# A change to a kernel

A Trainium2 kernel in Tile. Each change is traced through the code before it is run; then its result is given, and at the end why.

## The inputs

The reference program's inputs, by name, type and shape:

~~~text
L0_attn_a_x: float32 [16, 256, 128]
L0_attn_a_Wq: float32 [128, 128]
L0_attn_a_bq: float32 [128]
L0_attn_a_Wk: float32 [128, 128]
L0_attn_a_bk: float32 [128]
L0_attn_a_Wv: float32 [128, 128]
L0_attn_a_bv: float32 [128]
L0_attn_b_w_tor: float32 [128, 128]
L0_attn_b_b_tor: float32 [128]
L0_attn_b_in_proj_w: float32 [384, 128]
L0_attn_b_in_proj_b: float32 [384]
L0_attn_b_out_w: float32 [128, 128]
L0_attn_b_out_b: float32 [128]
L0_ffn_Wr: float32 [128, 8]
L0_ffn_Wg: float32 [8, 128, 512]
L0_ffn_Wu: float32 [8, 128, 512]
L0_ffn_Wd: float32 [8, 512, 128]
~~~

## The kernel

This version passes the check below.

~~~python
import math
from contextlib import ExitStack
import numpy as np
import concourse.bass as bass
import concourse.tile as tile
from concourse import mybir
from concourse._compat import with_exitstack
F32 = mybir.dt.float32
I32 = mybir.dt.int32
SP = mybir.EngineType.SP
SYNC = mybir.DependencyInfo(mybir.DependencyClass.Sync, mybir.DependencyReason.DATA)
AF = mybir.ActivationFunctionType
ALU = mybir.AluOpType
AX = mybir.AxisListType
PSUM = bass.MemoryType.PSUM
P = 128
S, T, C = 16, 256, 128
H, D = 16, 8
BS = 64
NE, HID = 8, 512
NHC = HID // P
NQ = T // BS
NG = S // 2
TQ = NG * P
CH = 512
NH = 2
QH = NQ // NH
GH = QH * NG
TH = GH * P
TOP = 2
TT = 256
NT = (TOP * TH + NE * (TT - 1)) // TT
NJ = TH // TT
RW = 132
EPS = 1e-5
SCALE = float(np.float32(1.0 / math.sqrt(D)))
RW_SCALE = 0.5 / math.sqrt(12)
NEG = -1e30
K_ID, K_HM, K_PM, K_M4, K_BIAS, K_DESC = 0, 128, 132, 148, 164, 196
K_ONE, K_TRI, K_STEP, K_LOW, K_NUM, K_END = 204, 332, 460, 468, 532, 564
B_Q, B_K, B_TOR, B_IQ, B_IK, B_IV = range(6)
def _constants():
    p = np.arange(P)[:, None]
    h = np.arange(H)[None, :]
    c = np.zeros((P, K_END), np.float32)
    c[:, K_ID : K_ID + P] = np.eye(P)
    c[:, K_HM : K_HM + 4] = (p // D) % 4 == np.arange(4)[None, :]
    c[:, K_PM : K_PM + H] = p // 64 == h % 2
    c[:, K_M4 : K_M4 + H] = p // 32 == h % 4
    eye = np.eye(S)
    band = eye + np.roll(eye, 1, axis=1) + np.roll(eye, -1, axis=1)
    pair = np.full((32, 32), NEG)
    pair[:S, :S] = band
    pair[S:, S:] = band
    c[:, K_BIAS : K_BIAS + 32] = np.tile(pair, (4, 1))
    c[:, K_DESC : K_DESC + NE] = NE - np.arange(NE)
    c[:, K_ONE : K_ONE + P] = 1.0
    c[:, K_TRI : K_TRI + P] = (p < np.arange(P)[None, :]) - 1.0
    c[:, K_STEP : K_STEP + NJ] = TT * np.arange(NJ)
    c[:, K_LOW : K_LOW + NE * NE] = np.tril(np.ones((NE, NE))).reshape(1, -1)
    c[:, K_NUM : K_NUM + NT] = np.arange(NT)
    return c
@with_exitstack
def hybrid_kernel(
    ctx: ExitStack,
    tc: tile.TileContext,
    x: bass.AP,
    wq: bass.AP,
    wk: bass.AP,
    wv: bass.AP,
    bv: bass.AP,
    w_tor_t: bass.AP,
    w_in_t: bass.AP,
    w_out_t: bass.AP,
    out_b: bass.AP,
    bias: bass.AP,
    consts: bass.AP,
    wr: bass.AP,
    wg: bass.AP,
    wu: bass.AP,
    wd: bass.AP,
    out: bass.AP,
):
    nc = tc.nc
    const = ctx.enter_context(tc.tile_pool(name="const", bufs=1))
    p1 = ctx.enter_context(tc.tile_pool(name="p1", bufs=1))
    p2 = ctx.enter_context(tc.tile_pool(name="p2", bufs=2))
    p3 = ctx.enter_context(tc.tile_pool(name="p3", bufs=3))
    dram = ctx.enter_context(tc.tile_pool(name="dram", bufs=1, space=bass.MemoryType.DRAM))
    ps_gu = ctx.enter_context(tc.tile_pool(name="ps_gu", bufs=3, space=PSUM))
    ps_acc = ctx.enter_context(tc.tile_pool(name="ps_acc", bufs=1, space=PSUM))
    ps_sc = ctx.enter_context(tc.tile_pool(name="ps_sc", bufs=2, space=PSUM))
    ps_mm = ctx.enter_context(tc.tile_pool(name="ps_mm", bufs=2, space=PSUM))
    xq = [const.tile([P, NG, C], F32, name=f"xq{q}") for q in range(NQ)]
    def load_x(q):
        for s2 in range(2):
            nc.sync.dma_start(
                out=xq[q][s2 * BS : (s2 + 1) * BS],
                in_=x.rearrange("(g s) t c -> s t g c", s=2)[s2, q * BS : (q + 1) * BS],
            )
    def load(name, src, shape, engine):
        t = const.tile(shape, F32, name=name)
        engine.dma_start(out=t, in_=src)
        return t
    load_x(0)
    k_sb = load("k_sb", consts, [P, K_END], nc.scalar)
    b_sb = load("b_sb", bias, [P, 6], nc.scalar)
    wq_sb = load("wq_sb", wq, [P, P], nc.scalar)
    wk_sb = load("wk_sb", wk, [P, P], nc.scalar)
    wv_sb = load("wv_sb", wv, [P, P], nc.scalar)
    bv_bc = load("bv_bc", bv.partition_broadcast(P), [P, C], nc.scalar)
    wr_sb = load("wr_sb", wr, [P, NE], nc.scalar)
    load_x(1)
    wt_sb = load("wt_sb", w_tor_t, [P, P], nc.sync)
    wi_sb = load("wi_sb", w_in_t, [P, 3 * P], nc.sync)
    wo_sb = load("wo_sb", w_out_t, [P, P], nc.sync)
    ob_bc = load("ob_bc", out_b.partition_broadcast(P), [P, C], nc.sync)
    load_x(2)
    load_x(3)
    ident = k_sb[:, K_ID : K_ID + P]
    head_masks = [k_sb[:, K_HM + j : K_HM + j + 1] for j in range(4)]
    pair_bias = k_sb[:, K_BIAS : K_BIAS + 32]
    desc = k_sb[:, K_DESC : K_DESC + NE]
    minus_half = const.tile([P, NG], F32, name="minus_half")
    nc.gpsimd.memset(minus_half, -0.5)
    def value_tiles(name, n, mask):
        tiles = [const.tile([P, n, H, D + 1], F32, name=f"{name}{i}") for i in range(2)]
        for t in tiles:
            for j in range(n):
                nc.gpsimd.tensor_copy(t[:, j, :, D], mask)
        return tiles
    mask_a = k_sb[:, K_PM : K_PM + H]
    mask_b = k_sb[:, K_M4 : K_M4 + H]
    va = value_tiles("va", 2, mask_a)
    vb = value_tiles("vb", 4, mask_b)
    ones = k_sb[:, K_ONE : K_ONE + P]
    tri = k_sb[:, K_TRI : K_TRI + P]
    step = k_sb[:, K_STEP : K_STEP + NJ]
    low = k_sb[:, K_LOW : K_LOW + NE * NE].rearrange("p (a b) -> p a b", b=NE)
    number = k_sb[0:1, K_NUM : K_NUM + NT]
    rows = [const.tile([P, GH, TOP, RW], F32, name=f"rows{i}") for i in range(1)]
    for t in rows:
        nc.gpsimd.memset(t[:, :, :, C + 1 : RW], 0.0)
    runs = [const.tile([P, NG + GH, NE], F32, name=f"runs{i}") for i in range(2)]
    for t in runs:
        nc.gpsimd.memset(t[:, 0:NG], 0.0)
    sorted_in = [dram.tile([NT * TT, RW], F32, name=f"sorted_in{i}") for i in range(NH)]
    sorted_out = [dram.tile([NT * TT, C], F32, name=f"sorted_out{i}") for i in range(NH)]
    zero = const.tile([P, RW], F32, name="zero")
    nc.gpsimd.memset(zero, 0.0)
    before, after = {}, {}
    for hf, t in enumerate(sorted_in):
        fill = nc.scalar.dma_start(
            out=t.rearrange("(n p) r -> p n r", p=P),
            in_=zero.unsqueeze(1).to_broadcast([P, NT * TT // P, RW]),
        )
        before[hf] = [fill.ins]
    def follow(ins, others):
        for other in others:
            tc.add_manual_dep(ins, other.name, SYNC, reason="rows by places read at run time")
    def psum(name):
        return ps_mm.tile([P, 512], F32, tag="mm", name=name)
    def layernorm_t(q, name, put, keep=None):
        stats = p2.tile([P, NG, 6], F32, tag="stats", name=f"st_{name}")
        mv = p2.tile([P, NG, 2], F32, tag="mv", name=f"mv_{name}")
        for g in range(NG):
            nc.vector.bn_stats(out=stats[:, g, :], in_=xq[q][:, g, :])
            nc.vector.bn_aggr(out=mv[:, g, :], in_=stats[:, g, :])
        veps = p2.tile([P, NG], F32, tag="veps", name=f"ve_{name}")
        nc.vector.tensor_scalar(veps, mv[:, :, 1], EPS, None, ALU.add)
        rstd = p2.tile([P, NG], F32, tag="rstd", name=f"rs_{name}")
        nc.gpsimd.tensor_tensor(rstd, veps, minus_half, ALU.pow)
        for half in range(2):
            if keep is None:
                ln = p2.tile([P, 4, C], F32, tag="ln", name=f"ln_{name}_{half}")
            pt = psum(f"lnp_{name}_{half}")
            for i in range(4):
                g = 4 * half + i
                lg = ln[:, i, :] if keep is None else keep(g)
                nc.vector.tensor_scalar(
                    lg, xq[q][:, g, :], mv[:, g, 0:1], rstd[:, g : g + 1],
                    ALU.subtract, ALU.mult,
                )
                nc.tensor.transpose(pt[:, i * P : (i + 1) * P], lg, ident)
            put(half, pt)
            yield
    def queries(qT, cols, src, w, col, name):
        pq = psum(f"q_{name}")
        nc.tensor.matmul(pq, lhsT=w, rhs=src, start=True, stop=True)
        nc.vector.tensor_scalar(
            qT[:, cols], pq, b_sb[:, col : col + 1], SCALE, ALU.add, ALU.mult
        )
    def keys(kx, cols, src, w, col, name):
        pk = psum(f"k_{name}")
        nc.tensor.matmul(pk, lhsT=w, rhs=src, start=True, stop=True)
        kT = p2.tile([P, CH], F32, tag="kT", name=f"kT_{name}")
        nc.scalar.activation(kT, pk, AF.Identity, bias=b_sb[:, col : col + 1])
        for j in range(4):
            nc.vector.tensor_scalar(kx[:, j, cols], kT, head_masks[j], None, ALU.mult)
    def copies(src, g, n, name):
        rep = p2.tile([P, 4, P], F32, tag="rep", name=f"rep_{name}")
        nc.gpsimd.tensor_copy(
            rep[:, 0:n, :].rearrange("p a (r k) -> p a r k", r=n),
            src[:, g * P : (g + 1) * P]
            .rearrange("p (a k) -> p a k", a=n)
            .unsqueeze(2)
            .to_broadcast([P, n, n, P // n]),
        )
        return rep
    def divided(o, name):
        o = o.rearrange("p (h d) -> p h d", d=D + 1)
        rec = p2.tile([P, H], F32, tag="rec", name=f"rec_{name}")
        nc.vector.reciprocal(rec, o[:, :, D])
        att = p2.tile([P, H, D], F32, tag="att", name=f"att_{name}")
        nc.vector.tensor_tensor(
            att, o[:, :, 0:D], rec.unsqueeze(2).to_broadcast([P, H, D]), ALU.mult
        )
        return att.rearrange("p h d -> p (h d)")
    def attention_a(q):
        lnT = p1.tile([P, TQ], F32, tag="lnT", name=f"lnA_{q}")
        qT = p1.tile([P, TQ], F32, tag="qT", name=f"qA_{q}")
        kx = p1.tile([P, 4, TQ], F32, tag="kx", name=f"kA_{q}")
        halves = [slice(0, CH), slice(CH, 2 * CH)]
        def put(half, pt):
            nc.scalar.copy(lnT[:, halves[half]], pt)
        yield from layernorm_t(q, f"A{q}", put)
        for cols in halves:
            n = f"A{q}_{cols.start}"
            queries(qT, cols, lnT[:, cols], wq_sb, B_Q, n)
            yield
            keys(kx, cols, lnT[:, cols], wk_sb, B_K, n)
            yield
        for g in range(NG):
            n = f"A{q}_{g}"
            blocks = [slice(g * P + b * BS, g * P + (b + 1) * BS) for b in range(2)]
            vt = va[g % 2]
            pv = psum(f"v_{n}")
            rep = copies(lnT, g, 2, n)
            for b in range(2):
                nc.tensor.matmul(
                    pv[:, b * P : (b + 1) * P], lhsT=rep[:, b], rhs=wv_sb,
                    start=True, stop=True,
                )
            nc.vector.tensor_tensor(
                vt[:, :, :, 0:D],
                pv[:, 0 : 2 * P].rearrange("p (b h d) -> p b h d", b=2, d=D),
                mask_a.unsqueeze(1).unsqueeze(3).to_broadcast([P, 2, H, D]),
                ALU.mult,
            )
            yield
            ex = p2.tile([P, H, BS], F32, tag="ex", name=f"ex_{n}")
            for r in range(4):
                rows = slice(32 * r, 32 * (r + 1))
                sc = ps_sc.tile([P, 512], F32, tag="sc", name=f"sc_{n}_{r}")
                for b in range(2):
                    nc.tensor.matmul(
                        sc[b * BS : (b + 1) * BS, 0 : 4 * BS],
                        lhsT=qT[rows, blocks[b]], rhs=kx[rows, :, blocks[b]],
                        start=True, stop=True,
                    )
                sc3 = sc[:, 0 : 4 * BS].rearrange("p (h k) -> p h k", k=BS)
                mx = p3.tile([P, 8], F32, tag="mx", name=f"mx_{n}_{r}")
                nc.vector.tensor_reduce(mx[:, 0:4], sc3, AX.X, ALU.max)
                nc.vector.tensor_tensor(
                    ex[:, 4 * r : 4 * r + 4, :], sc3,
                    mx[:, 0:4].unsqueeze(2).to_broadcast([P, 4, BS]), ALU.subtract,
                )
                if r % 2:
                    yield
            nc.scalar.activation(ex, ex, AF.Exp)
            eT = p2.tile([P, 8, P], F32, tag="eT", name=f"eT_{n}")
            for half in range(2):
                pt = psum(f"t_{n}_{half}")
                for i in range(4):
                    h = 8 * half + 2 * i
                    nc.tensor.transpose(
                        pt[:, i * P : (i + 1) * P],
                        ex[:, h : h + 2, :].rearrange("p h k -> p (h k)"), ident,
                    )
                nc.scalar.copy(
                    eT[:, 4 * half : 4 * half + 4, :].rearrange("p a b -> p (a b)"), pt
                )
                yield
            po = psum(f"o_{n}")
            for b in range(2):
                for i in range(8):
                    nc.tensor.matmul(
                        po[b * BS : (b + 1) * BS, i * 18 : (i + 1) * 18],
                        lhsT=eT[:, i, b * BS : (b + 1) * BS],
                        rhs=vt[:, b, 2 * i : 2 * i + 2, :].rearrange("p h d -> p (h d)"),
                        start=True, stop=True,
                    )
            att = divided(po[:, 0 : H * (D + 1)], n)
            nc.gpsimd.tensor_tensor(att, att, bv_bc, ALU.add)
            nc.gpsimd.tensor_tensor(xq[q][:, g, :], xq[q][:, g, :], att, ALU.add)
            yield
    def attention_b(q):
        lnT = p1.tile([P, BS, S], F32, tag="lnT", name=f"lnB_{q}")
        xt = p1.tile([P, TQ], F32, tag="xt", name=f"xt_{q}")
        qT = p1.tile([P, TQ], F32, tag="qT", name=f"qB_{q}")
        kx = p1.tile([P, 4, TQ], F32, tag="kx", name=f"kB_{q}")
        oT = p1.tile([P, S, BS], F32, tag="oT", name=f"oT_{q}")
        def put(half, pt):
            nc.scalar.copy(
                lnT.rearrange("c t s -> c s t")[:, 8 * half : 8 * half + 8, :],
                pt.rearrange("c (s t) -> c s t", t=BS),
            )
        yield from layernorm_t(q, f"B{q}", put)
        for g in range(NG):
            nc.gpsimd.tensor_tensor(xq[q][:, g, :], xq[q][:, g, :], ob_bc, ALU.add)
        ln_flat = lnT.rearrange("c t s -> c (t s)")
        for half in range(2):
            n = f"B{q}_{half}"
            cols = slice(half * CH, (half + 1) * CH)
            px = psum(f"xt_{n}")
            nc.tensor.matmul(px, lhsT=wt_sb, rhs=ln_flat[:, cols], start=True, stop=True)
            nc.scalar.activation(
                xt[:, cols], px, AF.Identity, bias=b_sb[:, B_TOR : B_TOR + 1]
            )
            yield
            queries(qT, cols, xt[:, cols], wi_sb[:, 0:P], B_IQ, n)
            yield
            keys(kx, cols, xt[:, cols], wi_sb[:, P : 2 * P], B_IK, n)
            yield
        for dg in range(NG // 2):
            for gg in range(2):
                g = 2 * dg + gg
                pv = psum(f"v_B{q}_{g}")
                rep = copies(xt, g, 4, f"B{q}_{g}")
                for j in range(4):
                    nc.tensor.matmul(
                        pv[:, j * P : (j + 1) * P], lhsT=rep[:, j],
                        rhs=wi_sb[:, 2 * P : 3 * P], start=True, stop=True,
                    )
                nc.vector.tensor_tensor(
                    vb[gg][:, :, :, 0:D],
                    pv.rearrange("p (j h d) -> p j h d", j=4, d=D),
                    mask_b.unsqueeze(1).unsqueeze(3).to_broadcast([P, 4, H, D]),
                    ALU.mult,
                )
                yield
            ex = p2.tile([P, 2, H, 32], F32, tag="ex", name=f"ex_B{q}_{dg}")
            for r in range(4):
                n = f"B{q}_{dg}_{r}"
                rows = slice(32 * r, 32 * (r + 1))
                sc = ps_sc.tile([P, 512], F32, tag="sc", name=f"sc_{n}")
                for gg in range(2):
                    for j in range(4):
                        c0 = (2 * dg + gg) * P + 32 * j
                        nc.tensor.matmul(
                            sc[32 * j : 32 * (j + 1), gg * P : (gg + 1) * P],
                            lhsT=qT[rows, c0 : c0 + 32], rhs=kx[rows, :, c0 : c0 + 32],
                            start=True, stop=True,
                        )
                sb = p2.tile([P, 8, 32], F32, tag="sb", name=f"sb_{n}")
                nc.vector.tensor_tensor(
                    sb, sc[:, 0 : 2 * P].rearrange("p (h k) -> p h k", k=32),
                    pair_bias.unsqueeze(1).to_broadcast([P, 8, 32]), ALU.add,
                )
                mx = p3.tile([P, 8], F32, tag="mx", name=f"mx_{n}")
                nc.vector.tensor_reduce(mx, sb, AX.X, ALU.max)
                nc.vector.tensor_tensor(
                    ex[:, :, 4 * r : 4 * r + 4, :],
                    sb.rearrange("p (g h) k -> p g h k", g=2),
                    mx.rearrange("p (g h) -> p g h", g=2)
                    .unsqueeze(3)
                    .to_broadcast([P, 2, 4, 32]),
                    ALU.subtract,
                )
                yield
            nc.scalar.activation(ex, ex, AF.Exp)
            for gg in range(2):
                g = 2 * dg + gg
                n = f"B{q}_{g}"
                pt = psum(f"t_{n}")
                for r in range(4):
                    nc.tensor.transpose(
                        pt[:, r * P : (r + 1) * P],
                        ex[:, gg, 4 * r : 4 * r + 4, :].rearrange("p h k -> p (h k)"),
                        ident,
                    )
                eT = p2.tile([P, 8, P], F32, tag="eT", name=f"eT_{n}")
                nc.scalar.copy(eT[:, 0:4, :].rearrange("p a b -> p (a b)"), pt)
                yield
                po = psum(f"o_{n}")
                for j in range(4):
                    for r in range(4):
                        nc.tensor.matmul(
                            po[32 * j : 32 * (j + 1), r * 36 : (r + 1) * 36],
                            lhsT=eT[:, r, 32 * j : 32 * (j + 1)],
                            rhs=vb[gg][:, j, 4 * r : 4 * r + 4, :].rearrange(
                                "p h d -> p (h d)"
                            ),
                            start=True, stop=True,
                        )
                att = divided(po[:, 0 : H * (D + 1)], n)
                yield
                pot = psum(f"ot_{n}")
                nc.tensor.transpose(pot[:, 0:P], att, ident)
                nc.scalar.activation(
                    oT.rearrange("c s t -> c t s")[:, 8 * g : 8 * g + 8, :],
                    pot[:, 0:P].rearrange("c (t s) -> c t s", s=S),
                    AF.Identity, bias=b_sb[:, B_IV : B_IV + 1],
                )
                yield
        for half in range(2):
            py = psum(f"y_B{q}_{half}")
            for i in range(4):
                s0 = 2 * (4 * half + i)
                nc.tensor.matmul(
                    py[:, i * P : (i + 1) * P],
                    lhsT=oT[:, s0 : s0 + 2, :].rearrange("c s t -> c (s t)"),
                    rhs=wo_sb, start=True, stop=True,
                )
            xs = xq[q][:, 4 * half : 4 * half + 4, :].rearrange("p g c -> p (g c)")
            nc.vector.tensor_tensor(xs, py, xs, ALU.add)
            yield
    def router(hf, layer, state):
        n = f"F{layer}{hf}"
        row = rows[0]
        pl = psum(f"lg_{n}")
        for qq in range(QH):
            q = QH * hf + qq
            lnT = p1.tile([P, TQ], F32, tag="lnF", name=f"ln_{n}_{qq}")
            def put(half, pt):
                nc.scalar.copy(lnT[:, half * CH : (half + 1) * CH], pt)
            def keep(g):
                return row[:, qq * NG + g, 0, 0:C]
            yield from layernorm_t(q, f"{n}_{qq}", put, keep)
            for g in range(NG):
                gg = qq * NG + g
                nc.tensor.matmul(
                    pl[:, gg * NE : (gg + 1) * NE],
                    lhsT=lnT[:, g * P : (g + 1) * P], rhs=wr_sb, start=True, stop=True,
                )
            nc.gpsimd.tensor_copy(
                row[:, qq * NG : (qq + 1) * NG, 1, 0:C], row[:, qq * NG : (qq + 1) * NG, 0, 0:C]
            )
            yield
        lg = p1.tile([P, GH, NE], F32, tag="lg", name=f"lgs_{n}")
        nc.vector.tensor_copy(
            lg.rearrange("p g e -> p (g e)"), pl[:, 0 : GH * NE]
        )
        def wide(t):
            return t.unsqueeze(2).to_broadcast([P, GH, NE])
        hots = p1.tile([P, TOP, GH, NE], F32, tag="hots", name=f"hots_{n}")
        def largest(values, i):
            top = p1.tile([P, GH], F32, tag=f"top{i}", name=f"top{i}_{n}")
            nc.vector.tensor_reduce(top, values, AX.X, ALU.max)
            hot = hots[:, i]
            nc.vector.tensor_tensor(hot, values, wide(top), ALU.is_equal)
            nc.vector.tensor_tensor(
                hot, hot, desc.unsqueeze(1).to_broadcast([P, GH, NE]), ALU.mult
            )
            first = p1.tile([P, GH], F32, tag=f"first{i}", name=f"first{i}_{n}")
            nc.vector.tensor_reduce(first, hot, AX.X, ALU.max)
            nc.vector.tensor_tensor(hot, hot, wide(first), ALU.is_equal)
            return top, hot
        v1, hot1 = largest(lg, 0)
        rest = p1.tile([P, GH, NE], F32, tag="rest", name=f"rest_{n}")
        nc.vector.scalar_tensor_tensor(rest, hot1, NEG, lg, ALU.mult, ALU.add)
        v2, hot2 = largest(rest, 1)
        yield
        ratio = p1.tile([P, GH], F32, tag="ratio", name=f"ratio_{n}")
        nc.vector.tensor_tensor(ratio, v2, v1, ALU.subtract)
        nc.scalar.activation(ratio, ratio, AF.Exp)
        first, last = runs
        nc.vector.tensor_tensor(first[:, NG:], hot1, hot2, ALU.add)
        taken = p1.tile([P, GH, NE], F32, tag="taken", name=f"taken_{n}")
        nc.gpsimd.tensor_copy(taken, first[:, NG:])
        by = 1
        while by < GH:
            nc.vector.tensor_tensor(
                last[:, NG:], first[:, NG:], first[:, NG - by : NG + GH - by], ALU.add
            )
            first, last = last, first
            by *= 2
        w1 = p1.tile([P, GH], F32, tag="w1", name=f"w1_{n}")
        nc.vector.tensor_scalar(w1, ratio, 1.0, None, ALU.add)
        nc.vector.reciprocal(w1, w1)
        nc.vector.tensor_scalar(row[:, :, 0, C], w1, RW_SCALE, None, ALU.mult)
        nc.vector.tensor_tensor(row[:, :, 1, C], row[:, :, 0, C], ratio, ALU.mult)
        yield
        pr = psum(f"rank_{n}")
        rank = pr[:, 0 : GH * NE]
        nc.tensor.matmul(
            rank, lhsT=tri, rhs=taken.rearrange("p g e -> p (g e)"), start=True, stop=False
        )
        nc.tensor.matmul(
            rank, lhsT=ones, rhs=first[:, NG:].rearrange("p g e -> p (g e)"),
            start=False, stop=True,
        )
        pn = psum(f"count_{n}")
        nc.tensor.matmul(
            pn[:, 0:NE], lhsT=ones, rhs=first[:, NG + GH - 1], start=True, stop=True
        )
        over = p1.tile([P, NE, NJ], F32, tag="over", name=f"over_{n}")
        nc.vector.tensor_tensor(
            over, pn[:, 0:NE].unsqueeze(2).to_broadcast([P, NE, NJ]),
            step.unsqueeze(1).to_broadcast([P, NE, NJ]), ALU.is_gt,
        )
        tiles = p1.tile([P, NE], F32, tag="tiles", name=f"tiles_{n}")
        nc.vector.tensor_reduce(tiles, over, AX.X, ALU.add)
        nc.vector.tensor_tensor(
            over, tiles.unsqueeze(1).to_broadcast([P, NE, NE]), low, ALU.mult
        )
        upto = p1.tile([P, NE], F32, tag="upto", name=f"upto_{n}")
        nc.vector.tensor_reduce(upto, over, AX.X, ALU.add)
        base = p1.tile([P, NE], F32, tag="base", name=f"base_{n}")
        nc.vector.tensor_tensor(base, upto, tiles, ALU.subtract)
        nc.vector.tensor_scalar(base, base, float(TT), None, ALU.mult)
        yield
        past = p1.tile([1, NT, NE - 1], F32, tag="past", name=f"past_{n}")
        nc.vector.tensor_tensor(
            past, number.unsqueeze(2).to_broadcast([1, NT, NE - 1]),
            upto[0:1, 0 : NE - 1].unsqueeze(1).to_broadcast([1, NT, NE - 1]), ALU.is_ge,
        )
        of = p1.tile([1, NT], F32, tag="of", name=f"of_{n}")
        nc.vector.tensor_reduce(of, past, AX.X, ALU.add)
        of_i = p2.tile([1, NT], I32, tag="of_i", name=f"of_i_{n}")
        nc.vector.tensor_copy(of_i, of)
        place = p1.tile([P, GH, NE], F32, tag="place", name=f"place_{n}")
        nc.vector.tensor_tensor(
            place, rank.rearrange("p (g e) -> p g e", e=NE),
            base.unsqueeze(1).to_broadcast([P, GH, NE]), ALU.add,
        )
        nc.vector.tensor_tensor(
            hots, hots, place.unsqueeze(1).to_broadcast([P, TOP, GH, NE]), ALU.mult
        )
        pos = p1.tile([P, TOP, GH], F32, tag="pos", name=f"pos_{n}")
        nc.vector.tensor_reduce(pos, hots, AX.X, ALU.add)
        pos_i = p2.tile([P, TOP, GH], I32, tag="pos_i", name=f"pos_i_{n}")
        nc.vector.tensor_copy(pos_i, pos)
        yield
        key = f"put_{n}"
        after[hf] = []
        for g in range(GH):
            for k in range(TOP):
                put_row = nc.gpsimd.indirect_dma_start(
                    out=sorted_in[hf],
                    out_offset=bass.IndirectOffsetOnAxis(ap=pos_i[:, k, g : g + 1], axis=0),
                    in_=row[:, g, k, :], in_offset=None,
                )
                tc.declare_no_dep(put_row.ins, group=key, reason="rows of different places")
                tc.add_to_no_dep_group(key, put_row.ins)
                follow(put_row.ins, before[hf])
                after[hf].append(put_row.ins)
            if g % 4 == 3:
                yield
        before[hf] = []
        state["of"], state["pos"] = of_i, pos_i
    def experts(hf, layer, state):
        of_i, pos_i = state["of"], state["pos"]
        n = f"F{layer}{hf}"
        src, dst = sorted_in[hf], sorted_out[hf]
        def fetch(i):
            t = p3.tile([P, 2, RW], F32, tag="xin", name=f"xin_{n}_{i}")
            got = nc.sync.dma_start(
                out=t.rearrange("p b r -> p (b r)"),
                in_=src[i * TT : (i + 1) * TT].rearrange("(p b) r -> p (b r)", b=2),
            )
            follow(got.ins, after[hf])
            before[hf].append(got.ins)
            e = nc.values_load(
                of_i[0:1, i : i + 1], engines=[SP], min_val=0, max_val=NE - 1,
                skip_runtime_bounds_check_because="a count of at most NE - 1 experts",
            )
            w = p3.tile([P, 3, HID], F32, tag="w", name=f"w_{n}_{i}")
            nc.sync.dma_start(out=w[:, 0], in_=wg[bass.ds(e, 1)].rearrange("e c h -> (e c) h"))
            nc.sync.dma_start(out=w[:, 1], in_=wu[bass.ds(e, 1)].rearrange("e c h -> (e c) h"))
            nc.sync.dma_start(
                out=w[:, 2].rearrange("p (n c) -> p n c", c=C),
                in_=wd[bass.ds(e, 1)].rearrange("e (n p) c -> p (e n) c", p=P),
            )
            return t, w
        def turned(i, t):
            pt = psum(f"xt_{n}_{i}")
            for b in range(2):
                nc.tensor.transpose(pt[:, b * P : (b + 1) * P], t[:, b, 0:C], ident)
            xT = p2.tile([P, TT], F32, tag="xT", name=f"xT_{n}_{i}")
            nc.scalar.copy(xT, pt[:, 0:TT])
            return xT
        fetched = [fetch(0), fetch(1)]
        xT = turned(0, fetched[0][0])
        pending = None
        def down(i, acc, pair, h):
            t, w = fetched[i]
            for j in range(2):
                hc = 2 * pair + j
                nc.tensor.matmul(
                    acc[:, 0:TT], lhsT=w[:, 2, hc * P : (hc + 1) * P],
                    rhs=h[:, j * TT : (j + 1) * TT],
                    start=(hc == 0), stop=(hc == NHC - 1),
                )
            if pair == 1:
                yT = p2.tile([P, TT], F32, tag="yT", name=f"yT_{n}_{i}")
                nc.scalar.copy(yT, acc[:, 0:TT])
                py = psum(f"y_{n}_{i}")
                for b in range(2):
                    nc.tensor.transpose(
                        py[:, b * P : (b + 1) * P], yT[:, b * P : (b + 1) * P], ident
                    )
                y = p2.tile([P, 2, C], F32, tag="y", name=f"yo_{n}_{i}")
                for b in range(2):
                    nc.scalar.activation(
                        y[:, b, :], py[:, b * P : (b + 1) * P], AF.Identity,
                        scale=t[:, b, C : C + 1],
                    )
                nc.sync.dma_start(
                    out=dst[i * TT : (i + 1) * TT].rearrange("(p b) c -> p (b c)", b=2),
                    in_=y.rearrange("p b c -> p (b c)"),
                )
        for i in range(NT):
            w = fetched[i][1]
            acc = ps_acc.tile([P, 512], F32, tag="acc", name=f"acc_{n}_{i}")
            for pair in range(2):
                m = f"{n}_{i}_{pair}"
                pg = ps_gu.tile([P, CH], F32, tag="gu", name=f"g_{m}")
                pu = ps_gu.tile([P, CH], F32, tag="gu", name=f"u_{m}")
                for k, p in ((0, pg), (1, pu)):
                    for j in range(2):
                        hs = slice((2 * pair + j) * P, (2 * pair + j + 1) * P)
                        nc.tensor.matmul(
                            p[:, j * TT : (j + 1) * TT], lhsT=w[:, k, hs], rhs=xT,
                            start=True, stop=True,
                        )
                th = p2.tile([P, CH], F32, tag="th", name=f"th_{m}")
                nc.scalar.activation(th, pg, AF.Tanh, scale=0.5)
                nc.vector.scalar_tensor_tensor(th, th, 1.0, pg, ALU.add, ALU.mult)
                h = p3.tile([P, CH], F32, tag="h", name=f"h_{m}")
                nc.vector.tensor_tensor(h, th, pu, ALU.mult)
                if pending is not None:
                    down(*pending)
                pending = (i, acc, pair, h)
                if pair == 0 and i + 2 < NT:
                    fetched.append(fetch(i + 2))
                if pair == 0 and i + 1 < NT:
                    xT_next = turned(i + 1, fetched[i + 1][0])
                yield
            xT = xT_next
        down(*pending)
        yield
        for g0 in range(0, GH, 4):
            for k in range(TOP):
                for g in range(g0, g0 + 4):
                    q, gq = QH * hf + g // NG, g % NG
                    nc.gpsimd.indirect_dma_start(
                        out=xq[q][:, gq, :], out_offset=None, in_=dst,
                        in_offset=bass.IndirectOffsetOnAxis(ap=pos_i[:, k, g : g + 1], axis=0),
                        compute_op=ALU.add,
                    )
            if layer == 2:
                q, gs = QH * hf + g0 // NG, slice(g0 % NG, g0 % NG + 4)
                for s2 in range(2):
                    nc.sync.dma_start(
                        out=out.rearrange("(g s) t c -> s t g c", s=2)[
                            s2, q * BS : (q + 1) * BS, gs
                        ],
                        in_=xq[q][s2 * BS : (s2 + 1) * BS, gs, :],
                    )
            yield
    states = {}
    def attend(kind, hf):
        layer = 1 if kind == "a" else 2
        states[layer, hf] = {}
        for q in range(QH * hf, QH * hf + QH):
            yield from (attention_a if kind == "a" else attention_b)(q)
        yield from router(hf, layer, states[layer, hf])
    ROUTER = 3 * QH + 4 + GH // 4
    STEPS = {"a": QH * (2 + 4 + NG * 6) + ROUTER, "b": QH * (2 + 6 + NG * 7 + 2) + ROUTER}
    UNITS = 2 * NT + 1
    def run(layer, hf, beside):
        main = experts(hf, layer, states[layer, hf])
        side = attend(*beside) if beside else iter(())
        rate = STEPS[beside[0]] / (0.92 * UNITS) if beside else 0.0
        due = 0.0
        for _ in main:
            due += rate
            while due >= 1.0:
                due -= 1.0
                next(side, None)
        for _ in side:
            pass
    for _ in attend("a", 0):
        pass
    run(1, 0, ("a", 1))
    run(1, 1, ("b", 0))
    run(2, 0, ("b", 1))
    run(2, 1, None)
def kernel(**inputs):
    import concourse.bacc as _bacc
    from concourse.bass_utils import run_bass_kernel_spmd as _run
    a = {k: np.asarray(v) for k, v in inputs.items()}
    in_b = a["L0_attn_b_in_proj_b"].reshape(3, P)
    arrays = {
        "x": a["L0_attn_a_x"],
        "wq": a["L0_attn_a_Wq"],
        "wk": a["L0_attn_a_Wk"],
        "wv": a["L0_attn_a_Wv"],
        "bv": a["L0_attn_a_bv"],
        "w_tor_t": a["L0_attn_b_w_tor"].T,
        "w_in_t": a["L0_attn_b_in_proj_w"].T,
        "w_out_t": a["L0_attn_b_out_w"].T,
        "out_b": a["L0_attn_b_out_b"],
        "bias": np.stack(
            [a["L0_attn_a_bq"], a["L0_attn_a_bk"], a["L0_attn_b_b_tor"], *in_b], axis=1
        ),
        "consts": _constants(),
        "wr": a["L0_ffn_Wr"],
        "wg": a["L0_ffn_Wg"],
        "wu": a["L0_ffn_Wu"],
        "wd": a["L0_ffn_Wd"],
    }
    nc = _bacc.Bacc("TRN2", target_bir_lowering=False, num_devices=1)
    args, in_map = [], {}
    for name, v in arrays.items():
        v = np.ascontiguousarray(v)
        in_map[f"in_{name}"] = v
        args.append(
            nc.dram_tensor(f"in_{name}", v.shape, F32, kind="ExternalInput").ap()
        )
    args.append(nc.dram_tensor("out_x", (S, T, C), F32, kind="ExternalOutput").ap())
    with tile.TileContext(nc) as tc:
        hybrid_kernel(tc, *args)
    r = _run(nc, [in_map], core_ids=[0])
    return r.results[0]["out_x"]
~~~

## The check

Each version is built for the chip and then run in the instruction-level simulator with its race detector on. The run must end, and the outputs must be finite and agree with the reference within bounds. A version can fail by a data race, a semaphore race, a deadlock, NaN or inf, wrong values, a read of memory that it has not written, or a refusal by the build. The simulator fills memory that was never written with NaN and refuses most reads of bytes that still belong to an earlier tile. Tile gives a tile its slot at its first write; tiles of one tag take their slots in the order in which the code first writes them, while other ready work may be reordered; a deadlock over slots is found when the kernel is built.

## Change 1, to the kernel above

~~~diff
--- before.py
+++ after.py
@@ -32,12 +32,13 @@
 NT = (TOP * TH + NE * (TT - 1)) // TT
 NJ = TH // TT
 RW = 132
+NS = 2 * NH
 EPS = 1e-5
 SCALE = float(np.float32(1.0 / math.sqrt(D)))
 RW_SCALE = 0.5 / math.sqrt(12)
 NEG = -1e30
 K_ID, K_HM, K_PM, K_M4, K_BIAS, K_DESC = 0, 128, 132, 148, 164, 196
-K_ONE, K_TRI, K_STEP, K_LOW, K_NUM, K_END = 204, 332, 460, 468, 532, 564
+K_ONE, K_TRI, K_STEP, K_LOW, K_NUM, K_DEST, K_PAD, K_END = 204, 332, 460, 468, 532, 556, 588, 589
 B_Q, B_K, B_TOR, B_IQ, B_IK, B_IV = range(6)
 def _constants():
     p = np.arange(P)[:, None]
@@ -59,6 +60,9 @@
     c[:, K_STEP : K_STEP + NJ] = TT * np.arange(NJ)
     c[:, K_LOW : K_LOW + NE * NE] = np.tril(np.ones((NE, NE))).reshape(1, -1)
     c[:, K_NUM : K_NUM + NT] = np.arange(NT)
+    place = np.arange(GH)[None, :, None] * P + p[:, :, None]
+    c[:, K_DEST : K_DEST + TOP * GH] = (TOP * place + np.arange(TOP)).reshape(P, TOP * GH)
+    c[:, K_PAD] = TOP * TH + p[:, 0]
     return c
 @with_exitstack
 def hybrid_kernel(
@@ -133,6 +137,14 @@
     mask_b = k_sb[:, K_M4 : K_M4 + H]
     va = value_tiles("va", 2, mask_a)
     vb = value_tiles("vb", 4, mask_b)
+    wv2 = const.tile([P, 2, P // 2], F32, name="wv2")
+    wi4 = const.tile([P, 4, P // 4], F32, name="wi4")
+    for t, src in ((wv2, wv_sb), (wi4, wi_sb[:, 2 * P : 3 * P])):
+        n = t.shape[1]
+        nc.gpsimd.tensor_copy(
+            t.rearrange("p t (i d) -> p t i d", d=D),
+            src.rearrange("p (i t d) -> p t i d", t=n, d=D),
+        )
     ones = k_sb[:, K_ONE : K_ONE + P]
     tri = k_sb[:, K_TRI : K_TRI + P]
     step = k_sb[:, K_STEP : K_STEP + NJ]
@@ -141,20 +153,26 @@
     rows = [const.tile([P, GH, TOP, RW], F32, name=f"rows{i}") for i in range(1)]
     for t in rows:
         nc.gpsimd.memset(t[:, :, :, C + 1 : RW], 0.0)
+        nc.vector.tensor_copy(
+            t.bitcast(I32)[:, :, :, C + 1],
+            k_sb[:, K_DEST : K_DEST + TOP * GH].rearrange("p (g k) -> p g k", k=TOP),
+        )
     runs = [const.tile([P, NG + GH, NE], F32, name=f"runs{i}") for i in range(2)]
     for t in runs:
         nc.gpsimd.memset(t[:, 0:NG], 0.0)
-    sorted_in = [dram.tile([NT * TT, RW], F32, name=f"sorted_in{i}") for i in range(NH)]
-    sorted_out = [dram.tile([NT * TT, C], F32, name=f"sorted_out{i}") for i in range(NH)]
+    sorted_in = [dram.tile([NT * TT, RW], F32, name=f"sorted_in{s}") for s in range(NS)]
+    results = [dram.tile([TOP * TH + P, C], F32, name=f"results{s}") for s in range(NS)]
     zero = const.tile([P, RW], F32, name="zero")
     nc.gpsimd.memset(zero, 0.0)
-    before, after = {}, {}
-    for hf, t in enumerate(sorted_in):
-        fill = nc.scalar.dma_start(
-            out=t.rearrange("(n p) r -> p n r", p=P),
+    nc.vector.tensor_copy(zero.bitcast(I32)[:, C + 1 : C + 2], k_sb[:, K_PAD : K_PAD + 1])
+    before, after, puts = {}, {}, {}
+    def fill(s):
+        done = nc.scalar.dma_start(
+            out=sorted_in[s].rearrange("(n p) r -> p n r", p=P),
             in_=zero.unsqueeze(1).to_broadcast([P, NT * TT // P, RW]),
         )
-        before[hf] = [fill.ins]
+        before[s] = done.ins
+    fill(0)
     def follow(ins, others):
         for other in others:
             tc.add_manual_dep(ins, other.name, SYNC, reason="rows by places read at run time")
@@ -197,16 +215,26 @@
         nc.scalar.activation(kT, pk, AF.Identity, bias=b_sb[:, col : col + 1])
         for j in range(4):
             nc.vector.tensor_scalar(kx[:, j, cols], kT, head_masks[j], None, ALU.mult)
-    def copies(src, g, n, name):
-        rep = p2.tile([P, 4, P], F32, tag="rep", name=f"rep_{name}")
-        nc.gpsimd.tensor_copy(
-            rep[:, 0:n, :].rearrange("p a (r k) -> p a r k", r=n),
-            src[:, g * P : (g + 1) * P]
-            .rearrange("p (a k) -> p a k", a=n)
+    def values(vt, src, g, n, w, name):
+        k = P // n
+        pv = psum(f"v_{name}")
+        for a in range(n):
+            part = src[:, g * P + a * k : g * P + (a + 1) * k]
+            for t in range(n):
+                nc.tensor.matmul(
+                    pv[t * k : (t + 1) * k, a * k : (a + 1) * k], lhsT=part, rhs=w[:, t],
+                    start=True, stop=True,
+                )
+        mask = mask_a if n == 2 else mask_b
+        nc.vector.tensor_tensor(
+            vt[:, :, :, 0:D].rearrange("p a (i t) d -> p (a i) t d", t=n),
+            pv[:, 0:P]
+            .rearrange("p (i d) -> p i d", d=D)
             .unsqueeze(2)
-            .to_broadcast([P, n, n, P // n]),
-        )
-        return rep
+            .to_broadcast([P, H, n, D]),
+            mask[:, 0:n].unsqueeze(1).unsqueeze(3).to_broadcast([P, H, n, D]),
+            ALU.mult,
+        )
     def divided(o, name):
         o = o.rearrange("p (h d) -> p h d", d=D + 1)
         rec = p2.tile([P, H], F32, tag="rec", name=f"rec_{name}")
@@ -234,19 +262,7 @@
             n = f"A{q}_{g}"
             blocks = [slice(g * P + b * BS, g * P + (b + 1) * BS) for b in range(2)]
             vt = va[g % 2]
-            pv = psum(f"v_{n}")
-            rep = copies(lnT, g, 2, n)
-            for b in range(2):
-                nc.tensor.matmul(
-                    pv[:, b * P : (b + 1) * P], lhsT=rep[:, b], rhs=wv_sb,
-                    start=True, stop=True,
-                )
-            nc.vector.tensor_tensor(
-                vt[:, :, :, 0:D],
-                pv[:, 0 : 2 * P].rearrange("p (b h d) -> p b h d", b=2, d=D),
-                mask_a.unsqueeze(1).unsqueeze(3).to_broadcast([P, 2, H, D]),
-                ALU.mult,
-            )
+            values(vt, lnT, g, 2, wv2, n)
             yield
             ex = p2.tile([P, H, BS], F32, tag="ex", name=f"ex_{n}")
             for r in range(4):
@@ -325,19 +341,7 @@
         for dg in range(NG // 2):
             for gg in range(2):
                 g = 2 * dg + gg
-                pv = psum(f"v_B{q}_{g}")
-                rep = copies(xt, g, 4, f"B{q}_{g}")
-                for j in range(4):
-                    nc.tensor.matmul(
-                        pv[:, j * P : (j + 1) * P], lhsT=rep[:, j],
-                        rhs=wi_sb[:, 2 * P : 3 * P], start=True, stop=True,
-                    )
-                nc.vector.tensor_tensor(
-                    vb[gg][:, :, :, 0:D],
-                    pv.rearrange("p (j h d) -> p j h d", j=4, d=D),
-                    mask_b.unsqueeze(1).unsqueeze(3).to_broadcast([P, 4, H, D]),
-                    ALU.mult,
-                )
+                values(vb[gg], xt, g, 4, wi4, f"B{q}_{g}")
                 yield
             ex = p2.tile([P, 2, H, 32], F32, tag="ex", name=f"ex_B{q}_{dg}")
             for r in range(4):
@@ -415,7 +419,8 @@
             xs = xq[q][:, 4 * half : 4 * half + 4, :].rearrange("p g c -> p (g c)")
             nc.vector.tensor_tensor(xs, py, xs, ALU.add)
             yield
-    def router(hf, layer, state):
+    def router(s):
+        hf, layer = s % NH, s // NH + 1
         n = f"F{layer}{hf}"
         row = rows[0]
         pl = psum(f"lg_{n}")
@@ -533,39 +538,36 @@
         nc.vector.tensor_copy(pos_i, pos)
         yield
         key = f"put_{n}"
-        after[hf] = []
+        after[s] = []
         for g in range(GH):
             for k in range(TOP):
                 put_row = nc.gpsimd.indirect_dma_start(
-                    out=sorted_in[hf],
+                    out=sorted_in[s],
                     out_offset=bass.IndirectOffsetOnAxis(ap=pos_i[:, k, g : g + 1], axis=0),
                     in_=row[:, g, k, :], in_offset=None,
                 )
                 tc.declare_no_dep(put_row.ins, group=key, reason="rows of different places")
                 tc.add_to_no_dep_group(key, put_row.ins)
-                follow(put_row.ins, before[hf])
-                after[hf].append(put_row.ins)
+                follow(put_row.ins, [before[s]])
+                after[s].append(put_row.ins)
             if g % 4 == 3:
                 yield
-        before[hf] = []
-        state["of"], state["pos"] = of_i, pos_i
-    def experts(hf, layer, state):
-        of_i, pos_i = state["of"], state["pos"]
-        n = f"F{layer}{hf}"
-        src, dst = sorted_in[hf], sorted_out[hf]
-        def fetch(i):
-            t = p3.tile([P, 2, RW], F32, tag="xin", name=f"xin_{n}_{i}")
+        experts_of[s] = of_i
+    experts_of = {}
+    def experts():
+        def fetch(s, i):
+            n = f"{s}_{i}"
+            t = p3.tile([P, 2, RW], F32, tag="xin", name=f"xin_{n}")
             got = nc.sync.dma_start(
                 out=t.rearrange("p b r -> p (b r)"),
-                in_=src[i * TT : (i + 1) * TT].rearrange("(p b) r -> p (b r)", b=2),
-            )
-            follow(got.ins, after[hf])
-            before[hf].append(got.ins)
+                in_=sorted_in[s][i * TT : (i + 1) * TT].rearrange("(p b) r -> p (b r)", b=2),
+            )
+            follow(got.ins, after[s])
             e = nc.values_load(
-                of_i[0:1, i : i + 1], engines=[SP], min_val=0, max_val=NE - 1,
+                experts_of[s][0:1, i : i + 1], engines=[SP], min_val=0, max_val=NE - 1,
                 skip_runtime_bounds_check_because="a count of at most NE - 1 experts",
             )
-            w = p3.tile([P, 3, HID], F32, tag="w", name=f"w_{n}_{i}")
+            w = p3.tile([P, 3, HID], F32, tag="w", name=f"w_{n}")
             nc.sync.dma_start(out=w[:, 0], in_=wg[bass.ds(e, 1)].rearrange("e c h -> (e c) h"))
             nc.sync.dma_start(out=w[:, 1], in_=wu[bass.ds(e, 1)].rearrange("e c h -> (e c) h"))
             nc.sync.dma_start(
@@ -573,18 +575,14 @@
                 in_=wd[bass.ds(e, 1)].rearrange("e (n p) c -> p (e n) c", p=P),
             )
             return t, w
-        def turned(i, t):
-            pt = psum(f"xt_{n}_{i}")
+        def turned(s, i, t):
+            pt = psum(f"xt_{s}_{i}")
             for b in range(2):
                 nc.tensor.transpose(pt[:, b * P : (b + 1) * P], t[:, b, 0:C], ident)
-            xT = p2.tile([P, TT], F32, tag="xT", name=f"xT_{n}_{i}")
+            xT = p2.tile([P, TT], F32, tag="xT", name=f"xT_{s}_{i}")
             nc.scalar.copy(xT, pt[:, 0:TT])
             return xT
-        fetched = [fetch(0), fetch(1)]
-        xT = turned(0, fetched[0][0])
-        pending = None
-        def down(i, acc, pair, h):
-            t, w = fetched[i]
+        def down(s, i, t, w, acc, pair, h):
             for j in range(2):
                 hc = 2 * pair + j
                 nc.tensor.matmul(
@@ -593,28 +591,41 @@
                     start=(hc == 0), stop=(hc == NHC - 1),
                 )
             if pair == 1:
-                yT = p2.tile([P, TT], F32, tag="yT", name=f"yT_{n}_{i}")
+                n = f"{s}_{i}"
+                yT = p2.tile([P, TT], F32, tag="yT", name=f"yT_{n}")
                 nc.scalar.copy(yT, acc[:, 0:TT])
-                py = psum(f"y_{n}_{i}")
+                py = psum(f"y_{n}")
                 for b in range(2):
                     nc.tensor.transpose(
                         py[:, b * P : (b + 1) * P], yT[:, b * P : (b + 1) * P], ident
                     )
-                y = p2.tile([P, 2, C], F32, tag="y", name=f"yo_{n}_{i}")
+                y = p3.tile([P, 2, C], F32, tag="y", name=f"yo_{n}")
                 for b in range(2):
                     nc.scalar.activation(
                         y[:, b, :], py[:, b * P : (b + 1) * P], AF.Identity,
                         scale=t[:, b, C : C + 1],
                     )
-                nc.sync.dma_start(
-                    out=dst[i * TT : (i + 1) * TT].rearrange("(p b) c -> p (b c)", b=2),
-                    in_=y.rearrange("p b c -> p (b c)"),
-                )
-        for i in range(NT):
-            w = fetched[i][1]
-            acc = ps_acc.tile([P, 512], F32, tag="acc", name=f"acc_{n}_{i}")
+                for b in range(2):
+                    put_row = nc.gpsimd.indirect_dma_start(
+                        out=results[s],
+                        out_offset=bass.IndirectOffsetOnAxis(
+                            ap=t.bitcast(I32)[:, b, C + 1 : C + 2], axis=0
+                        ),
+                        in_=y[:, b, :], in_offset=None,
+                    )
+                    key = f"result_{s}"
+                    tc.declare_no_dep(put_row.ins, group=key, reason="rows of different places")
+                    tc.add_to_no_dep_group(key, put_row.ins)
+                    puts.setdefault(s, []).append(put_row.ins)
+        todo = [(s, i) for s in range(NS) for i in range(NT)]
+        fetched = [fetch(*todo[0]), fetch(*todo[1])]
+        xT = turned(*todo[0], fetched[0][0])
+        pending = None
+        for at, (s, i) in enumerate(todo):
+            t, w = fetched.pop(0)
+            acc = ps_acc.tile([P, 512], F32, tag="acc", name=f"acc_{s}_{i}")
             for pair in range(2):
-                m = f"{n}_{i}_{pair}"
+                m = f"{s}_{i}_{pair}"
                 pg = ps_gu.tile([P, CH], F32, tag="gu", name=f"g_{m}")
                 pu = ps_gu.tile([P, CH], F32, tag="gu", name=f"u_{m}")
                 for k, p in ((0, pg), (1, pu)):
@@ -631,26 +642,29 @@
                 nc.vector.tensor_tensor(h, th, pu, ALU.mult)
                 if pending is not None:
                     down(*pending)
-                pending = (i, acc, pair, h)
-                if pair == 0 and i + 2 < NT:
-                    fetched.append(fetch(i + 2))
-                if pair == 0 and i + 1 < NT:
-                    xT_next = turned(i + 1, fetched[i + 1][0])
+                pending = (s, i, t, w, acc, pair, h)
+                if pair == 0 and at + 2 < len(todo):
+                    fetched.append(fetch(*todo[at + 2]))
+                if pair == 0 and at + 1 < len(todo):
+                    xT_next = turned(*todo[at + 1], fetched[0][0])
                 yield
             xT = xT_next
         down(*pending)
         yield
-        for g0 in range(0, GH, 4):
+    def combine(s):
+        hf, last = s % NH, s // NH + 1 == 2
+        for part in range(2 * QH):
+            q, gs = QH * hf + part // 2, slice(4 * (part % 2), 4 * (part % 2) + 4)
+            rows_of = slice(part * 4 * P * TOP, (part + 1) * 4 * P * TOP)
+            t = p2.tile([P, 4, TOP, C], F32, tag="back", name=f"back_{s}_{part}")
+            got = nc.sync.dma_start(
+                out=t.rearrange("p g k c -> p g (k c)"),
+                in_=results[s][rows_of].rearrange("(g p k) c -> p g (k c)", p=P, k=TOP),
+            )
+            follow(got.ins, puts[s])
             for k in range(TOP):
-                for g in range(g0, g0 + 4):
-                    q, gq = QH * hf + g // NG, g % NG
-                    nc.gpsimd.indirect_dma_start(
-                        out=xq[q][:, gq, :], out_offset=None, in_=dst,
-                        in_offset=bass.IndirectOffsetOnAxis(ap=pos_i[:, k, g : g + 1], axis=0),
-                        compute_op=ALU.add,
-                    )
-            if layer == 2:
-                q, gs = QH * hf + g0 // NG, slice(g0 % NG, g0 % NG + 4)
+                nc.vector.tensor_tensor(xq[q][:, gs], xq[q][:, gs], t[:, :, k], ALU.add)
+            if last:
                 for s2 in range(2):
                     nc.sync.dma_start(
                         out=out.rearrange("(g s) t c -> s t g c", s=2)[
@@ -659,34 +673,39 @@
                         in_=xq[q][s2 * BS : (s2 + 1) * BS, gs, :],
                     )
             yield
-    states = {}
     def attend(kind, hf):
-        layer = 1 if kind == "a" else 2
-        states[layer, hf] = {}
         for q in range(QH * hf, QH * hf + QH):
             yield from (attention_a if kind == "a" else attention_b)(q)
-        yield from router(hf, layer, states[layer, hf])
+        yield from router((0 if kind == "a" else NH) + hf)
+    def beside(s):
+        if s > 0:
+            yield from combine(s - 1)
+        if s + 1 < NS:
+            yield from attend("a" if s == 0 else "b", (s + 1) % NH)
     ROUTER = 3 * QH + 4 + GH // 4
-    STEPS = {"a": QH * (2 + 4 + NG * 6) + ROUTER, "b": QH * (2 + 6 + NG * 7 + 2) + ROUTER}
-    UNITS = 2 * NT + 1
-    def run(layer, hf, beside):
-        main = experts(hf, layer, states[layer, hf])
-        side = attend(*beside) if beside else iter(())
-        rate = STEPS[beside[0]] / (0.92 * UNITS) if beside else 0.0
-        due = 0.0
-        for _ in main:
+    STEPS_A = QH * (2 + 4 + NG * 6) + ROUTER
+    STEPS_B = 2 * QH + QH * (2 + 6 + NG * 7 + 2) + ROUTER
+    STEPS = [STEPS_A, STEPS_B, STEPS_B, 2 * QH]
+    for _ in attend("a", 0):
+        pass
+    for s in range(1, NS):
+        fill(s)
+    main = experts()
+    for s in range(NS):
+        side = beside(s)
+        rate, due = STEPS[s] / (0.8 * 2 * NT), 0.0
+        for _ in range(2 * NT):
+            next(main)
             due += rate
             while due >= 1.0:
                 due -= 1.0
                 next(side, None)
         for _ in side:
             pass
-    for _ in attend("a", 0):
+    for _ in main:
         pass
-    run(1, 0, ("a", 1))
-    run(1, 1, ("b", 0))
-    run(2, 0, ("b", 1))
-    run(2, 1, None)
+    for _ in combine(NS - 1):
+        pass
 def kernel(**inputs):
     import concourse.bacc as _bacc
     from concourse.bass_utils import run_bass_kernel_spmd as _run
~~~

### Trace

1. Hunks in order.
- `NS = 4`; K_DEST 556, K_PAD 588, K_END 589.
- `_constants` writes destination rows and pad rows.
- New const tiles `wv2` [128,2,64], `wi4` [128,4,32], written by GpSimd.
- `rows` column C+1 gets int32 destinations; `zero` column C+1 the pad row; four `sorted_in`, four `results` [2176,128]; `fill(s)`.
- `copies` becomes `values`: n*n matmuls into one "mm" bank, one multiply; both callers changed.
- `router(s)` scatters into `sorted_in[s]` and sets `experts_of[s]` after its scatter loop.
- `experts()` is one generator over 92 tiles; `y` moves to p3 and is scattered into `results[s]`.
- `combine(s)` loads tag "back" and adds into `xq`.
- New driver with `beside(s)` and rate factor 0.8.

2. Constants. QH=2, GH=16, TH=2048, NJ=8, NT=(4096+2040)//256=23. K_NUM uses 532..554, K_DEST 556..587 (TOP*GH=32), K_PAD 588. No overlap. Destination = 2*(g*128+p)+k, range 0..4095. Pad = TOP*TH+p = 4096+p, range 4096..4223.

3. Size of `results`. `TOP * TH + P` = 4096+128 = 4224 rows, so the 2176 in step 1 is wrong. Pad rows 4096..4223 are in bounds. `combine` reads part*1024..(part+1)*1024 for parts 0..3, rows 0..4095, as (g p k), which matches 2*(g*128+p)+k. Part 2 covers router groups 8..11: q = 2hf+1, gs 0..3, as `gg = qq*NG+g` requires.

4. Is every `results` row written before it is read? Each token's two rows are placed in `sorted_in` and return through one of 23 tiles. The loads wait by `follow(got.ins, puts[s])`, which holds only the puts traced so far; step 8 tests that. Within one scatter, real rows have unique destinations. A pad row at sorted row r carries 4096 + r%128, since `fill` uses "(n p)". In a fetch, r = i*256+2p+b, so partitions p and p+64 give the same r%128. Two pad rows in one DMA can share an index. The Trainium skill, DMA: Bandwidth & Descriptors, says a repeated destination index keeps one writer's data. These rows are never read by `combine`. Writes to them across scatters sit in the `result_{s}` no-dep group and are unordered: a possible race at run time.

5. `values`, n=2: k=64. `wv2[:, t]` holds heads h=2i+t. The output `pv[t*64:(t+1)*64, a*64:(a+1)*64]` has block a's 64 keys, heads of parity t. The read "(i d)" gives index a*8+i, 16 = H entries. `vt` "(a i) t" is head 2i+t'; `mask_a[:,0:2]` is p//64==t', so the kept value has t=t'. For n=4: k=32, outputs start at 0/32/64/96, columns 0..127 are all written, index a*4+i gives 16. Each matmul has start and stop set and nothing accumulates. K=128 throughout, so one row tile writes the bank. The multiply has one PSUM input. The arithmetic matches the old block.

6. Does the side generator finish in time? `todo` runs across segments, and at `pair == 0` the main generator calls `fetch(*todo[at + 2])`. At i=21 of segment s, `todo[at+2]` is (s+1, 0). That fetch reads `after[s+1]` and `experts_of[s+1]` while tracing. i=21, pair 0 is the 43rd `next(main)` of the segment, after 42 rounds of side steps. Rate = STEPS/36.8; 42 rounds give floor(42*STEPS/36.8) side calls.
Real yields, router: per qq 2+1 = 3, so 6; then yields after `largest`, after `w1`, after `base`, after `pos_i` = 4; scatter 4; total 14 = ROUTER. `experts_of[s] = of_i` runs on the call after the last yield.
attention_a: 2 + 4 + per g (1 + 2 + 2 + 1 = 6)*8 = 54; STEPS_A = 108+14 = 122. Calls: 42*122/36.8 = 139 ≥ 123. Closed for s=0.
attention_b: 2 + 6 + per dg (2 + 4 + 2*3 = 12)*4 + 2 = 58, against NG*7 = 56 in place of 48 in the constant; the constant overcounts by 8 per q, which only raises the rate. Real: 4+116+14 = 134; STEPS_B = 4+132+14 = 150; 42*150/36.8 = 171 ≥ 135. Both dictionaries are set in time.

7. The first fetches use `after[0]`, complete from `attend("a", 0)`. `fill(1..3)` are traced before any router that needs `before[s]`. Each `sorted_in[s]` is filled once, scattered once, read after `follow(got.ins, after[s])`; the removed `before[hf].append` guarded a reuse that no longer exists.

8. Are all puts of s-1 traced when `combine(s-1)` starts? `down` runs one step late through `pending`. After the 46th `next(main)` of segment s-1, pending = (s-1, 22, pair 1), not yet issued. The first `next(main)` of segment s traces gate/up of (s,0), then `down(*pending)` with its two scatters, then yields. The side's first call comes after that: `next(main)` precedes `next(side, None)`. So `puts[s-1]` has all 46. For s=3, `for _ in main` runs the final `down` before `combine(3)`. Closed by loop order.

9. Order of `xq` use. beside(1): combine(0) updates half 0, then attention b on half 0. beside(2): combine(1) updates half 1, then b on half 1. beside(3): combine(2), `last` true (2//2+1), stores half 0; combine(3) stores half 1. For s=1, 1//2+1=1, not last. Correct.

10. Slots. "xin"/"w", 3 bufs: at pair 0 of tile at, `down` of at-1 is traced before fetch at+2, so live are at, at+1, at+2 once the scatters of at-1 that read `t` finish; those wait on `y`. `of_i`, 2 bufs: of_i(s+1) is written during s, and of_i(s-1)'s last reader was fetch at i=20 of s-1. `acc`, 1 buf: first write of the next `acc` is at pair 1, after the pair-1 `down` evacuates. `rows[0]` is rewritten by router s+1 after the scatters that read it. `pl` holds one "mm" slot over yields while the other slot cycles, each tile consumed before the next yield except within attention, where `pt`/`po` are consumed in the same step. No cycle appears.

11. `row` column C+1: memset of C+1..RW, then the Vector copy fp32→int32 on the same tile; the router writes only 0:C and C. Values below 2^24 convert exactly. The bits travel as fp32 subnormals only through plain DMAs; `turned` reads 0:C.

12. SBUF per partition: removed "rep" 2×2048 = 4096 B. Added "back" 2×4096 = 8192, `y` 3072 against 2048, `wv2`+`wi4` 1024, constants 100. Net about +6.2 KiB. Totals: const about 16 (xq)+2.3+6 (weights)+2.3+4.6 (va, vb)+16.5 (rows)+3 ≈ 51 KiB; p1 about 4×5+16+4 ≈ 40; p2 about 50; p3 18+3.1+6+3+0.1 ≈ 30. Near 171 of 208 KiB.

13. Weighing. Shapes, indices, slots and trace order close. The riskiest new access is the scatter into `results[s]`: the readers are closed by `follow(got.ins, puts[s])`, but pad rows 4096..4223 get repeated, unordered writes within and across scatters. An almost empty tile gives such repeats on every schedule; with 5888 sorted rows and 4096 real ones, 1792 pad rows land on 128 destinations from scatters that `declare_no_dep` leaves unordered. That is a write against write in DRAM that nothing orders, so a data race is the forecast; if it goes unflagged, the outputs would agree.

Verdict before the run: it fails with a data race (chance of passing: 45 in 100).

### Result

The version failed with a data race.

~~~text
RaceCondition: Single-core race (core 0)
WRITE(results0_148) without proper synchronization with prior op WRITE(results0_148) that updates DMASW6_49 to 208, but this WRITE only waited on DMASW6_49 >= 192. Both are SDMA packets (numbered per (queue, engine) ring, over the whole run, in the order their producers registered them): prior is packet #102 on SWDGE queue 0 (qPoolDynamic) engine 11; current is packets on SWDGE queue 0 (qPoolDynamic) engines 3,11 (#104 on engine 0): one is a single packet on engine 11 and the other is sprayed over several engines, of which that one is not known to move, alone, the bytes both touch, so no ring  [cut]
Prior Instruction I-4268 :  PL DMACopy wait:S[Activation_49]>=244 out=[dt.float32@results0_148_set:[[128, 4224], [1, 128]]] in=[dt.float32@yo_0_19_4263_set:[[256, 128], [1, 128]], dt.int32@xin_0_19_3930_set+129:[[264, 128], [1, 1]], R[Pool_last_index_4266]] queue=qPoolDynamic mode=Copy oob_is_err=True cce_op=AluOpType.bypass single_packet=False ant_dge_precooked=False  update:S[DMASW6_49]+=16
Current Instruction I-4323 :  PL DMACopy wait:S[Activation_49]>=248 out=[dt.float32@results0_148_set:[[128, 4224], [1, 128]]] in=[dt.float32@yo_0_20_4318_set:[[256, 128], [1, 128]], dt.int32@xin_0_20_4090_set+129:[[264, 128], [1, 1]], R[Pool_last_index_4321]] queue=qPoolDynamic mode=Copy oob_is_err=True cce_op=AluOpType.bypass single_packet=False ant_dge_precooked=False  update:S[DMASW0_49]+=16
~~~

## Trying a fix

Step 13 found it: `I-4268` scatters `yo_0_19`, `I-4323` scatters `yo_0_20` into `results0_148`, waiting for `DMASW6_49` 192, not 208. The message, cut at its end, names no row; shared pad rows 4096..4223 are the likely overlap. Each sorted row needs its own pad destination.

~~~diff
--- before.py
+++ after.py
@@ -39,5 +39,5 @@
 NEG = -1e30
 K_ID, K_HM, K_PM, K_M4, K_BIAS, K_DESC = 0, 128, 132, 148, 164, 196
-K_ONE, K_TRI, K_STEP, K_LOW, K_NUM, K_DEST, K_PAD, K_END = 204, 332, 460, 468, 532, 556, 588, 589
+K_ONE, K_TRI, K_STEP, K_LOW, K_NUM, K_DEST, K_PAD, K_END = 204, 332, 460, 468, 532, 556, 588, 634
 B_Q, B_K, B_TOR, B_IQ, B_IK, B_IV = range(6)
 def _constants():
@@ -63,5 +63,5 @@
     place = np.arange(GH)[None, :, None] * P + p[:, :, None]
     c[:, K_DEST : K_DEST + TOP * GH] = (TOP * place + np.arange(TOP)).reshape(P, TOP * GH)
-    c[:, K_PAD] = TOP * TH + p[:, 0]
+    c[:, K_PAD:K_END] = TOP * TH + P * np.arange(NT * TT // P)[None, :] + p
     return c
 @with_exitstack
@@ -162,15 +162,19 @@
         nc.gpsimd.memset(t[:, 0:NG], 0.0)
     sorted_in = [dram.tile([NT * TT, RW], F32, name=f"sorted_in{s}") for s in range(NS)]
-    results = [dram.tile([TOP * TH + P, C], F32, name=f"results{s}") for s in range(NS)]
-    zero = const.tile([P, RW], F32, name="zero")
+    results = [dram.tile([TOP * TH + NT * TT, C], F32, name=f"results{s}") for s in range(NS)]
+    zero = const.tile([P, C], F32, name="zero")
     nc.gpsimd.memset(zero, 0.0)
-    nc.vector.tensor_copy(zero.bitcast(I32)[:, C + 1 : C + 2], k_sb[:, K_PAD : K_PAD + 1])
+    pads = const.tile([P, NT * TT // P, RW - C], F32, name="pads")
+    nc.gpsimd.memset(pads, 0.0)
+    nc.vector.tensor_copy(pads.bitcast(I32)[:, :, 1], k_sb[:, K_PAD:K_END])
     before, after, puts = {}, {}, {}
     def fill(s):
-        done = nc.scalar.dma_start(
-            out=sorted_in[s].rearrange("(n p) r -> p n r", p=P),
-            in_=zero.unsqueeze(1).to_broadcast([P, NT * TT // P, RW]),
-        )
-        before[s] = done.ins
+        places = sorted_in[s].rearrange("(n p) r -> p n r", p=P)
+        body = nc.scalar.dma_start(
+            out=places[:, :, 0:C],
+            in_=zero.unsqueeze(1).to_broadcast([P, NT * TT // P, C]),
+        )
+        tail = nc.scalar.dma_start(out=places[:, :, C:RW], in_=pads)
+        before[s] = [body.ins, tail.ins]
     fill(0)
     def follow(ins, others):
@@ -549,5 +553,5 @@
                 tc.declare_no_dep(put_row.ins, group=key, reason="rows of different places")
                 tc.add_to_no_dep_group(key, put_row.ins)
-                follow(put_row.ins, [before[s]])
+                follow(put_row.ins, before[s])
                 after[s].append(put_row.ins)
             if g % 4 == 3:
~~~

Sorted row r now carries pad row 4096 + r, so pad rows 4096..9983 are distinct, also within one scatter, and `results` has 9984 rows. Both fills precede the router's scatters. `k_sb` and `pads` add under 1 KiB per partition to the trace's total near 171 of 208. Risks are the narrow second fill, with 16-byte runs, and a fault in a later segment that the early stop hid. Passing is more likely than not. Chance of passing: 78 in 100.

The patched version passed the check.

The run confirms that distinct pad rows remove the reported race, and that the two fills and the later segments pass; it was not run on a chip. The patch cures the fault for the check: the scatters stay unordered and the group's reason becomes true. It gives up DRAM, 5760 more rows in each `results`, and adds one fill DMA per segment. "Each sorted row needs its own pad destination" is too strong: ordering the scatters would also have removed the race. No run tested repeats within one scatter alone.

## Why change 1 failed

The check wants an order between two writes to the same bytes, and a no-dep group removes the one that Tile would draw, so its reason must hold for every row unless the writes are ordered by other means. The Trainium skill, DMA: Bandwidth & Descriptors, says that nothing orders DMAs across the 16 engines. Before the change, tile i was stored to its own rows, `dst[i * TT : (i + 1) * TT]`.

By the code, `combine` reads rows 0..4095 only, so a chip's outputs would not depend on which write lands (not run).

On a chip. Only the checker objects to this; by the code and the pages no harm to the result on a chip follows (not run).

The trace in hindsight. Steps 4 and 13 decided it. The result settles step 13's doubt: the overlap is flagged, between scatters of different tiles. Step 4's second finding, partitions p and p+64 sharing an index inside one DMA, was not what the message reported; the patched version removes it too.

False: step 1, "[2176,128]"; the size is 4224 rows, corrected in step 3. Step 10, "each tile consumed before the next yield": besides `pl`, the router's `pr` is held over a yield, since `rank` is written before the yield after `base` and read for `place` after it. Step 12, "p2 about 50": the tags, with "back", sum to about 44 KiB.

To carry over. When a change scatters by indices read at run time and declares the scatters independent, count the destinations of padding rows as well as real ones. To pass the check, rows of different scatters in the group need different destinations, or an order by other means, even where nothing reads them.
